# Reordering the start-up of the first two chunks on the tensor, scalar and vector engines, with separate schedules for picks and pair sums and a different PSUM target for the warm-up matmuls

A Trainium2 kernel in raw Bass, reviewed for correctness before it was run.

## The reference

~~~python
import numpy as np
import jax
import jax.numpy as jnp
def _softmax(x, axis=-1):
    return jax.nn.softmax(x, axis=axis)
def _gelu(x):
    return jax.nn.gelu(x, approximate=True)
def _silu(x):
    return jax.nn.silu(x)
def _sigmoid(x):
    return jax.nn.sigmoid(x)
def _layernorm(x, axis=-1, eps=1e-05):
    m = jnp.mean(x, axis=axis, keepdims=True)
    v = jnp.var(x, axis=axis, keepdims=True)
    return (x - m) / jnp.sqrt(v + eps)
def _scatter_add(tgt, idx, src, axis=0):
    return tgt.at[idx].add(src)
def _segment_sum(src, seg, n):
    return jax.ops.segment_sum(src, seg, n)
kernel_name = 'mk_dlrm_tower_d1_rec_r8_524a89'
def setup_inputs(seed: int=0):
    np.random.seed(seed)
    _w = jnp.asarray
    def _rec_inputs():
        import jax
        import jax.numpy as jnp
        _tk = jax.random.key(seed)
        dense_ctx = jax.random.normal(jax.random.fold_in(_tk, 190), (512, 16), jnp.float32)
        ids = jnp.stack([jax.random.randint(jax.random.fold_in(_tk, 200 + f), (512,), 0, v, jnp.int32) for f, v in enumerate([1250, 1250, 125000, 1250, 1250, 125000, 125000, 12500, 125000, 1000, 1000, 125000, 1000, 1250, 1000, 12500, 1250, 125000, 1000, 12500, 12500, 12500, 1000, 12500, 12500, 1000, 12500, 1000, 125000, 1000, 1000, 1250, 1000, 1250, 12500, 1250, 1250, 1000, 12500])], axis=1)
        tbl_0 = 0.05 * jax.random.normal(jax.random.fold_in(_tk, 500 + 0), (1250, 16), jnp.float32)
        tbl_1 = 0.05 * jax.random.normal(jax.random.fold_in(_tk, 500 + 1), (1250, 16), jnp.float32)
        tbl_2 = 0.05 * jax.random.normal(jax.random.fold_in(_tk, 500 + 2), (125000, 16), jnp.float32)
        tbl_3 = 0.05 * jax.random.normal(jax.random.fold_in(_tk, 500 + 3), (1250, 16), jnp.float32)
        tbl_4 = 0.05 * jax.random.normal(jax.random.fold_in(_tk, 500 + 4), (1250, 16), jnp.float32)
        tbl_5 = 0.05 * jax.random.normal(jax.random.fold_in(_tk, 500 + 5), (125000, 16), jnp.float32)
        tbl_6 = 0.05 * jax.random.normal(jax.random.fold_in(_tk, 500 + 6), (125000, 16), jnp.float32)
        tbl_7 = 0.05 * jax.random.normal(jax.random.fold_in(_tk, 500 + 7), (12500, 16), jnp.float32)
        tbl_8 = 0.05 * jax.random.normal(jax.random.fold_in(_tk, 500 + 8), (125000, 16), jnp.float32)
        tbl_9 = 0.05 * jax.random.normal(jax.random.fold_in(_tk, 500 + 9), (1000, 16), jnp.float32)
        tbl_10 = 0.05 * jax.random.normal(jax.random.fold_in(_tk, 500 + 10), (1000, 16), jnp.float32)
        tbl_11 = 0.05 * jax.random.normal(jax.random.fold_in(_tk, 500 + 11), (125000, 16), jnp.float32)
        tbl_12 = 0.05 * jax.random.normal(jax.random.fold_in(_tk, 500 + 12), (1000, 16), jnp.float32)
        tbl_13 = 0.05 * jax.random.normal(jax.random.fold_in(_tk, 500 + 13), (1250, 16), jnp.float32)
        tbl_14 = 0.05 * jax.random.normal(jax.random.fold_in(_tk, 500 + 14), (1000, 16), jnp.float32)
        tbl_15 = 0.05 * jax.random.normal(jax.random.fold_in(_tk, 500 + 15), (12500, 16), jnp.float32)
        tbl_16 = 0.05 * jax.random.normal(jax.random.fold_in(_tk, 500 + 16), (1250, 16), jnp.float32)
        tbl_17 = 0.05 * jax.random.normal(jax.random.fold_in(_tk, 500 + 17), (125000, 16), jnp.float32)
        tbl_18 = 0.05 * jax.random.normal(jax.random.fold_in(_tk, 500 + 18), (1000, 16), jnp.float32)
        tbl_19 = 0.05 * jax.random.normal(jax.random.fold_in(_tk, 500 + 19), (12500, 16), jnp.float32)
        tbl_20 = 0.05 * jax.random.normal(jax.random.fold_in(_tk, 500 + 20), (12500, 16), jnp.float32)
        tbl_21 = 0.05 * jax.random.normal(jax.random.fold_in(_tk, 500 + 21), (12500, 16), jnp.float32)
        tbl_22 = 0.05 * jax.random.normal(jax.random.fold_in(_tk, 500 + 22), (1000, 16), jnp.float32)
        tbl_23 = 0.05 * jax.random.normal(jax.random.fold_in(_tk, 500 + 23), (12500, 16), jnp.float32)
        tbl_24 = 0.05 * jax.random.normal(jax.random.fold_in(_tk, 500 + 24), (12500, 16), jnp.float32)
        tbl_25 = 0.05 * jax.random.normal(jax.random.fold_in(_tk, 500 + 25), (1000, 16), jnp.float32)
        tbl_26 = 0.05 * jax.random.normal(jax.random.fold_in(_tk, 500 + 26), (12500, 16), jnp.float32)
        tbl_27 = 0.05 * jax.random.normal(jax.random.fold_in(_tk, 500 + 27), (1000, 16), jnp.float32)
        tbl_28 = 0.05 * jax.random.normal(jax.random.fold_in(_tk, 500 + 28), (125000, 16), jnp.float32)
        tbl_29 = 0.05 * jax.random.normal(jax.random.fold_in(_tk, 500 + 29), (1000, 16), jnp.float32)
        tbl_30 = 0.05 * jax.random.normal(jax.random.fold_in(_tk, 500 + 30), (1000, 16), jnp.float32)
        tbl_31 = 0.05 * jax.random.normal(jax.random.fold_in(_tk, 500 + 31), (1250, 16), jnp.float32)
        tbl_32 = 0.05 * jax.random.normal(jax.random.fold_in(_tk, 500 + 32), (1000, 16), jnp.float32)
        tbl_33 = 0.05 * jax.random.normal(jax.random.fold_in(_tk, 500 + 33), (1250, 16), jnp.float32)
        tbl_34 = 0.05 * jax.random.normal(jax.random.fold_in(_tk, 500 + 34), (12500, 16), jnp.float32)
        tbl_35 = 0.05 * jax.random.normal(jax.random.fold_in(_tk, 500 + 35), (1250, 16), jnp.float32)
        tbl_36 = 0.05 * jax.random.normal(jax.random.fold_in(_tk, 500 + 36), (1250, 16), jnp.float32)
        tbl_37 = 0.05 * jax.random.normal(jax.random.fold_in(_tk, 500 + 37), (1000, 16), jnp.float32)
        tbl_38 = 0.05 * jax.random.normal(jax.random.fold_in(_tk, 500 + 38), (12500, 16), jnp.float32)
        _rk = jax.random.fold_in(_tk, 7)
        W_top1 = 0.05 * jax.random.normal(jax.random.fold_in(_tk, 801), (400, 512), jnp.float32)
        W_top2 = 0.0441942 * jax.random.normal(jax.random.fold_in(_tk, 802), (512, 256), jnp.float32)
        W_top3 = 0.0625 * jax.random.normal(jax.random.fold_in(_tk, 803), (256, 1), jnp.float32)
        b_top1 = jnp.zeros((512,), jnp.float32)
        b_top2 = jnp.zeros((256,), jnp.float32)
        return (dense_ctx, ids, tbl_0, tbl_1, tbl_2, tbl_3, tbl_4, tbl_5, tbl_6, tbl_7, tbl_8, tbl_9, tbl_10, tbl_11, tbl_12, tbl_13, tbl_14, tbl_15, tbl_16, tbl_17, tbl_18, tbl_19, tbl_20, tbl_21, tbl_22, tbl_23, tbl_24, tbl_25, tbl_26, tbl_27, tbl_28, tbl_29, tbl_30, tbl_31, tbl_32, tbl_33, tbl_34, tbl_35, tbl_36, tbl_37, tbl_38, W_top1, b_top1, W_top2, b_top2, W_top3)
    dense_ctx, ids, tbl_0, tbl_1, tbl_2, tbl_3, tbl_4, tbl_5, tbl_6, tbl_7, tbl_8, tbl_9, tbl_10, tbl_11, tbl_12, tbl_13, tbl_14, tbl_15, tbl_16, tbl_17, tbl_18, tbl_19, tbl_20, tbl_21, tbl_22, tbl_23, tbl_24, tbl_25, tbl_26, tbl_27, tbl_28, tbl_29, tbl_30, tbl_31, tbl_32, tbl_33, tbl_34, tbl_35, tbl_36, tbl_37, tbl_38, W_top1, b_top1, W_top2, b_top2, W_top3 = _rec_inputs()
    def _L0_rec_setup():
        import jax, jax.numpy as jnp
        import numpy as np
        M_FIELDS = 39
        EMB_D = 16
        UNITS = [128, 128, 128]
        BATCH = 256
        def _cin_forward(x, ws, bs):
            b, m, D = x.shape
            prev = x
            logit = []
            for k in range(len(ws)):
                h = prev.shape[1]
                z = jnp.einsum('bmd,bhd->bdmh', x, prev).reshape(b, D, m * h)
                t = jnp.einsum('bdc,co->bdo', z, ws[k]) + bs[k]
                t = jnp.transpose(t, (0, 2, 1))
                norm = jnp.sqrt(jnp.sum(t * t, axis=(-2, -1), keepdims=True))
                t = t / norm
                logit.append(t)
                prev = t
            return jnp.sum(jnp.concatenate(logit, axis=1), axis=-1)
        key = jax.random.key(seed)
        ks = jax.random.split(key, 4)
        x = jax.random.normal(ks[0], (BATCH, M_FIELDS, EMB_D), dtype=jnp.float32)
        w0 = jax.random.normal(ks[1], (M_FIELDS * M_FIELDS, UNITS[0]), dtype=jnp.float32) * 0.05
        w1 = jax.random.normal(ks[2], (UNITS[0] * M_FIELDS, UNITS[1]), dtype=jnp.float32) * 0.05
        w2 = jax.random.normal(ks[3], (UNITS[1] * M_FIELDS, UNITS[2]), dtype=jnp.float32) * 0.05
        b0 = jnp.zeros((UNITS[0],), dtype=jnp.float32)
        b1 = jnp.zeros((UNITS[1],), dtype=jnp.float32)
        b2 = jnp.zeros((UNITS[2],), dtype=jnp.float32)
        return {'x': x, 'w0': w0, 'w1': w1, 'w2': w2, 'b0': b0, 'b1': b1, 'b2': b2}
    _L0_rec_all = _L0_rec_setup()
    _L0_rec_in = {k: v for k, v in _L0_rec_all.items() if k in ('w0', 'w1', 'w2', 'b0', 'b1', 'b2')}
    del _L0_rec_all
    return {'dense_ctx': dense_ctx, 'ids': ids, 'tbl_0': tbl_0, 'tbl_1': tbl_1, 'tbl_2': tbl_2, 'tbl_3': tbl_3, 'tbl_4': tbl_4, 'tbl_5': tbl_5, 'tbl_6': tbl_6, 'tbl_7': tbl_7, 'tbl_8': tbl_8, 'tbl_9': tbl_9, 'tbl_10': tbl_10, 'tbl_11': tbl_11, 'tbl_12': tbl_12, 'tbl_13': tbl_13, 'tbl_14': tbl_14, 'tbl_15': tbl_15, 'tbl_16': tbl_16, 'tbl_17': tbl_17, 'tbl_18': tbl_18, 'tbl_19': tbl_19, 'tbl_20': tbl_20, 'tbl_21': tbl_21, 'tbl_22': tbl_22, 'tbl_23': tbl_23, 'tbl_24': tbl_24, 'tbl_25': tbl_25, 'tbl_26': tbl_26, 'tbl_27': tbl_27, 'tbl_28': tbl_28, 'tbl_29': tbl_29, 'tbl_30': tbl_30, 'tbl_31': tbl_31, 'tbl_32': tbl_32, 'tbl_33': tbl_33, 'tbl_34': tbl_34, 'tbl_35': tbl_35, 'tbl_36': tbl_36, 'tbl_37': tbl_37, 'tbl_38': tbl_38, 'W_top1': W_top1, 'b_top1': b_top1, 'W_top2': W_top2, 'b_top2': b_top2, 'W_top3': W_top3, 'L0_rec_w0': _L0_rec_in['w0'], 'L0_rec_w1': _L0_rec_in['w1'], 'L0_rec_w2': _L0_rec_in['w2'], 'L0_rec_b0': _L0_rec_in['b0'], 'L0_rec_b1': _L0_rec_in['b1'], 'L0_rec_b2': _L0_rec_in['b2']}
def reference(dense_ctx, ids, tbl_0, tbl_1, tbl_2, tbl_3, tbl_4, tbl_5, tbl_6, tbl_7, tbl_8, tbl_9, tbl_10, tbl_11, tbl_12, tbl_13, tbl_14, tbl_15, tbl_16, tbl_17, tbl_18, tbl_19, tbl_20, tbl_21, tbl_22, tbl_23, tbl_24, tbl_25, tbl_26, tbl_27, tbl_28, tbl_29, tbl_30, tbl_31, tbl_32, tbl_33, tbl_34, tbl_35, tbl_36, tbl_37, tbl_38, W_top1, b_top1, W_top2, b_top2, W_top3, L0_rec_w0, L0_rec_w1, L0_rec_w2, L0_rec_b0, L0_rec_b1, L0_rec_b2):
    import jax
    import jax.numpy as jnp
    def _L0_rec_ref(x, w0, w1, w2, b0, b1, b2):
        import jax, jax.numpy as jnp
        import numpy as np
        M_FIELDS = 39
        EMB_D = 16
        UNITS = [128, 128, 128]
        BATCH = 256
        def _cin_forward(x, ws, bs):
            b, m, D = x.shape
            prev = x
            logit = []
            for k in range(len(ws)):
                h = prev.shape[1]
                z = jnp.einsum('bmd,bhd->bdmh', x, prev).reshape(b, D, m * h)
                t = jnp.einsum('bdc,co->bdo', z, ws[k]) + bs[k]
                t = jnp.transpose(t, (0, 2, 1))
                norm = jnp.sqrt(jnp.sum(t * t, axis=(-2, -1), keepdims=True))
                t = t / norm
                logit.append(t)
                prev = t
            return jnp.sum(jnp.concatenate(logit, axis=1), axis=-1)
        return _cin_forward(x, [w0, w1, w2], [b0, b1, b2])
    e = jnp.stack([tbl_0[ids[:, 0]], tbl_1[ids[:, 1]], tbl_2[ids[:, 2]], tbl_3[ids[:, 3]], tbl_4[ids[:, 4]], tbl_5[ids[:, 5]], tbl_6[ids[:, 6]], tbl_7[ids[:, 7]], tbl_8[ids[:, 8]], tbl_9[ids[:, 9]], tbl_10[ids[:, 10]], tbl_11[ids[:, 11]], tbl_12[ids[:, 12]], tbl_13[ids[:, 13]], tbl_14[ids[:, 14]], tbl_15[ids[:, 15]], tbl_16[ids[:, 16]], tbl_17[ids[:, 17]], tbl_18[ids[:, 18]], tbl_19[ids[:, 19]], tbl_20[ids[:, 20]], tbl_21[ids[:, 21]], tbl_22[ids[:, 22]], tbl_23[ids[:, 23]], tbl_24[ids[:, 24]], tbl_25[ids[:, 25]], tbl_26[ids[:, 26]], tbl_27[ids[:, 27]], tbl_28[ids[:, 28]], tbl_29[ids[:, 29]], tbl_30[ids[:, 30]], tbl_31[ids[:, 31]], tbl_32[ids[:, 32]], tbl_33[ids[:, 33]], tbl_34[ids[:, 34]], tbl_35[ids[:, 35]], tbl_36[ids[:, 36]], tbl_37[ids[:, 37]], tbl_38[ids[:, 38]]], axis=1)
    z = _L0_rec_ref(e, L0_rec_w0, L0_rec_w1, L0_rec_w2, L0_rec_b0, L0_rec_b1, L0_rec_b2)
    z = z.reshape(z.shape[0], -1)
    h = jnp.concatenate([z, dense_ctx], axis=1)
    h = jnp.maximum(h @ W_top1 + b_top1, 0.0)
    h = jnp.maximum(h @ W_top2 + b_top2, 0.0)
    y = h @ W_top3
    return y
_drawn_inputs = setup_inputs
def setup_inputs(seed=0):
    import zlib
    import numpy as np
    out = dict(_drawn_inputs(seed))
    spreads = {'b_top1': (0.0, 0.1),
     'b_top2': (0.0, 0.1),
     'L0_rec_b0': (0.0, 0.1),
     'L0_rec_b1': (0.0, 0.1),
     'L0_rec_b2': (0.0, 0.1)}
    factors = {'tbl_0': 8.0,
     'tbl_1': 8.0,
     'tbl_2': 8.0,
     'tbl_3': 8.0,
     'tbl_4': 8.0,
     'tbl_5': 8.0,
     'tbl_6': 8.0,
     'tbl_7': 8.0,
     'tbl_8': 8.0,
     'tbl_9': 8.0,
     'tbl_10': 8.0,
     'tbl_11': 8.0,
     'tbl_12': 8.0,
     'tbl_13': 8.0,
     'tbl_14': 8.0,
     'tbl_15': 8.0,
     'tbl_16': 8.0,
     'tbl_17': 8.0,
     'tbl_18': 8.0,
     'tbl_19': 8.0,
     'tbl_20': 8.0,
     'tbl_21': 8.0,
     'tbl_22': 8.0,
     'tbl_23': 8.0,
     'tbl_24': 8.0,
     'tbl_25': 8.0,
     'tbl_26': 8.0,
     'tbl_27': 8.0,
     'tbl_28': 8.0,
     'tbl_29': 8.0,
     'tbl_30': 8.0,
     'tbl_31': 8.0,
     'tbl_32': 8.0,
     'tbl_33': 8.0,
     'tbl_34': 8.0,
     'tbl_35': 8.0,
     'tbl_36': 8.0,
     'tbl_37': 8.0,
     'tbl_38': 8.0,
     'L0_rec_w0': 5.954,
     'L0_rec_w1': 8.0,
     'L0_rec_w2': 8.0}
    for name, (base, spread) in spreads.items():
        noise = np.random.default_rng([zlib.crc32(name.encode()), seed]).standard_normal(out[name].shape)
        drawn = base * np.exp(spread * noise) if base else spread * noise
        out[name] = jnp.asarray(drawn.astype(out[name].dtype))
    for name, factor in factors.items():
        out[name] = (out[name] * factor).astype(out[name].dtype)
    return out
~~~

## The kernel before

This version passed the check below.

Parts that the change does not touch are left out, as marked.

~~~python
import concourse.bass as bass
import numpy as np
from concourse import mybir
from contextlib import ExitStack
FIELDS = 39
EMB = 16
BATCH = 512
UNITS = 128
TOP1, TOP2 = 512, 256
CB = 32
CHUNKS = BATCH // CB
ROWS = CB * EMB
COLS = 128
TILES = ROWS // COLS
GATHERS = 10
SLOT_FIELDS = 128 // CB
LAST_SLOTS = FIELDS * CB - (GATHERS - 1) * 128
OFFSETS = (FIELDS + 1) // 2
PER_TILE = 128 // FIELDS
PAIR_OFFSETS = list(range(2, OFFSETS))
PAIR_TILES = len(PAIR_OFFSETS) // PER_TILE
PAIR_ROWS = PER_TILE * FIELDS
EXTRA = 128 - PAIR_ROWS
EXTRA_PAIRS = [(0, 0, 1, FIELDS - 1), (2, 2 * EXTRA, 2 * EXTRA + 1, 2 * EXTRA - 1)]
SQUARES = PAIR_TILES
PAIR_GROUPS = [[0, 1], [2, 3], [4, 5], [6]]
NP = len(PAIR_GROUPS)
DIRECT = 2
EXAMPLES = 128 // FIELDS
DIRECT_GATHERS = -(-CB // EXAMPLES)
BATCHES = [(0, 4), (4, 8), (8, DIRECT_GATHERS)]
NB = len(BATCHES)
PICKS = PAIR_TILES + 2
SCRATCH_FIELDS = FIELDS + 5 * SLOT_FIELDS
DMA_SCRATCH = 4096
# ... lines 36 to 40 left out
PER_BANK = 4
A_BANKS = 5
BANKS = -(-FIELDS // PER_BANK)
D_BANKS = BANKS - A_BANKS
A_FIELDS = A_BANKS * PER_BANK - 1
D_FIELDS = FIELDS - A_FIELDS
ADDS = A_BANKS - 1
LEFT = (D_FIELDS - 3, D_FIELDS - 2)
TOTAL = (D_FIELDS - 4) % PER_BANK
MERGES = 3
A_RING, D_RING = 2, 3
SUMS = 5
LEAD = 7
PATTERN = ["D", "A"] * 5
JOBS = []
# ... lines 56 to 58 left out
NJ = len(JOBS)
JOB_AT = {j: n for n, j in enumerate(JOBS)}
def step_at(it, q):
    return JOB_AT[(1, it, q) if q < TILES else (2, it - 1, q - TILES)]
FINISHES = [(0, 0, None, None), (0, 1, (0, 3), (0, 16)), (1, 0, (step_at(1, 0), 3), (step_at(1, 1), 0))]
# ... lines 64 to 72 left out
FINISH_NO = {(k, c): f for f, (k, c, _, _) in enumerate(FINISHES)}
NORMS = [([(0, 0)], None, None, None), ([(0, 1)], (1, 1), (1, 0), (1, 4)),
         ([(1, 0)], (step_at(1, 1), 3), (step_at(1, 1), 1), (step_at(1, 1), 9))]
for _it in range(1, CHUNKS + 1):
    if _it < CHUNKS - 1:
        NORMS.append(([(0, _it + 1)], (step_at(_it, 4), 1), (step_at(_it, 4), 0), (step_at(_it, 4), 6)))
    _items = [(1, _it)] if _it < CHUNKS else []
    _items += [(2, _it - 2)] if _it >= 2 else []
    NORMS.append((_items, (step_at(_it, 5), 7), (step_at(_it, 5), 3), (step_at(_it, 6), 2)))
NORMS.append(([(2, CHUNKS - 1)], None, None, None))
HALVES_AT = {}
for _b, (_items, _, _, _at) in enumerate(NORMS):
    for _k, _c in _items:
        if _at and _k < 2:
            if _c == (1 if _k == 0 else 0):
                HALVES_AT[_k + 1, _c] = (1, 3) if _k == 0 else (step_at(1, 1), 4)
            else:
                HALVES_AT[_k + 1, _c] = (step_at(_c - 1, 5), 0) if _k == 0 else (step_at(_c, 6), 1)
NORM_NO = {item: b for b, (items, _, _, _) in enumerate(NORMS) for item in items}
PAIRS_AT, SQUARES_AT, PAIR_MATMULS_AT = {}, {}, {}
for _c in range(1, CHUNKS):
    _it = _c - 1
    if _c < DIRECT:
        continue
    if _it == 1:
        _made = [(step_at(_it, 1), 6), (step_at(_it, 1), 12), (step_at(_it, 1), 17), (step_at(_it, 2), 5)]
        _summed = {(step_at(_it, 1), 5): [0], (step_at(_it, 1), 8): [1], (step_at(_it, 2), 0): [2],
                   (step_at(_it, 2), 2): [3], (step_at(_it, 2), 4): [4], (step_at(_it, 2), 6): [5],
                   (step_at(_it, 2), 8): [6]}
    else:
        _first = (step_at(_it, 0), 2) if _it == 2 else (step_at(_it - 1, 7), 12)
        _made = [_first, (step_at(_it, 0), 12), (step_at(_it, 1), 12), (step_at(_it, 2), 5)]
        _summed = {(step_at(_it, 0), 5): [0], (step_at(_it, 0), 8): [1], (step_at(_it, 1), 1): [2],
                   (step_at(_it, 1), 4): [3], (step_at(_it, 2), 1): [4], (step_at(_it, 2), 4): [5],
                   (step_at(_it, 2), 8): [6]}
    SQUARES_AT[step_at(_it, 1), 3] = _c
    PAIRS_AT.update({at: (_c, p) for p, at in enumerate(_made)})
    PAIR_MATMULS_AT.update({at: (_c, tiles) for at, tiles in _summed.items()})
TURNS_AT = {((0, 4) if _c == 1 else (step_at(_c - 1, 3), 2)): _c for _c in range(1, CHUNKS)}
TURN_COPIES_AT = {((0, 2) if _c == 1 else (step_at(_c - 1, 3), 1)): _c for _c in range(1, CHUNKS)}
W_LOADS = {1: [(0, 16), (16, 28), (28, 39)], 2: [(0, 14), (14, 27), (27, 39)]}
W_PIECES = {1: [(0, 16), (16, 28), (28, 39)], 2: [(0, 7), (7, 14), (14, 21), (21, 27), (27, 33), (33, 39)]}
GATHER_STEPS = [(0, 2), (1, 2), (2, 2), (3, 1)]
W2_HIGH_AT = {(0, 4): 0, (1, 1): 1, (1, 2): 2, (1, 3): 3, (2, 1): 4, (2, 2): 5}
W2_LOW_AT = {(1, 4): 0, (1, 14): 1, (2, 6): 2, (2, 14): 3, (3, 10): 4, (4, 8): 5}
LEAD_BATCHES = {1: 1, 4: 2}
CTX_ROWS = 2 * 32 + EMB
CTX_STEP = step_at(5, 0)
TOP_AT = {(NJ - 1, 2): 0, (NJ - 1, 4): 1, (NJ - 1, 6): 2}
FEATURE_AT = [0, BATCH, 2 * BATCH + CB]
def cin_kernel(nc, first_in, idx_in, base_in, table, ctx_t, w0a, w0b, w1, w2, b0, b1, b2,
               w_top1, b_top1, w_top2, b_top2, w_top3, out):
    f32, f32r, i32 = mybir.dt.float32, mybir.dt.float32r, mybir.dt.int32
    ALU, ACT, AX = mybir.AluOpType, mybir.ActivationFunctionType, mybir.AxisListType
    F32_MAX = float(np.finfo(np.float32).max)
    scratch = nc.dram_tensor("x_scratch", [CHUNKS, SCRATCH_FIELDS * CB, EMB], f32, kind="Internal").ap()
    with ExitStack() as ctx:
        def sb(name, shape, dt=f32):
            return ctx.enter_context(nc.sbuf_tensor(name, shape, dt))
        def pb(name):
            return ctx.enter_context(nc.psum_tensor(name, [128, 512], f32))
        def sem(name):
            return ctx.enter_context(nc.semaphore(name))
        first_sb = sb("first_sb", [128, DIRECT * DIRECT_GATHERS + 1], i32)
        first_idx = sb("first_idx", [128, DIRECT * DIRECT_GATHERS], i32)
        ids_sb = sb("ids_sb", [128, CHUNKS * GATHERS], i32)
        base_sb = sb("base_sb", [128, GATHERS], i32)
        idx = sb("idx", [128, 2, GATHERS], i32)
        gathered = sb("gathered", [128, 2, GATHERS, EMB])
        x_pairs = sb("x_pairs", [128, PAIR_TILES + 2, ROWS])
        x_rot = x_pairs[:, 0:PAIR_TILES, :]
        x_reps = [x_pairs[:, PAIR_TILES + i, :] for i in range(2)]
        x_rep = x_reps[0]
        z0 = sb("z0", [128, PAIR_TILES + 1, ROWS])
        w0_sb = sb("w0_sb", [128, PAIR_TILES + 1, UNITS])
        z0s = sb("z0s", [PAIR_ROWS, ROWS], f32r)
        w0s = sb("w0s", [PAIR_ROWS, UNITS], f32r)
        low_rows = sb("low_rows", [128, 2])
        ones = sb("ones", [128, 128])
        identity = sb("identity", [128, 128])
        w_raw = {k: sb(f"w{k}_raw", [128, FIELDS, UNITS]) for k in (1, 2)}
        w_hi = {k: sb(f"w{k}_hi", [128, FIELDS, UNITS], f32r) for k in (1, 2)}
        w_lo = {k: sb(f"w{k}_lo", [128, FIELDS, UNITS], f32r) for k in (1, 2)}
        t = sb("t", [128, 3, ROWS])
        squares = sb("squares", [128, ROWS])
        dsum = sb("dsum", [128, 3, CB])
        ssq = sb("ssq", [128, 3, CB])
        root = sb("root", [128, 3, CB])
# ... lines 161 to 182 left out
        btop2_sb = sb("btop2_sb", [128, TOP2 // 128])
        top1_sb = w_raw[1][:, 0:12, :].rearrange("p (k a) u -> p k (a u)", k=3)
        top1c_raw = w_raw[1][0:CTX_ROWS, 12:16, :].rearrange("p a u -> p (a u)")
        ctx_raw = w_raw[1][0:CTX_ROWS, 16:20, :].rearrange("p a u -> p (a u)")
        top2_sb = w_raw[1][:, 20:28, :].rearrange("p (k a) u -> p k (a u)", k=TOP1 // 128)
        h1 = w_raw[2][:, 0:16, :].rearrange("p (k a) u -> p k (a u)", k=TOP1 // 128)
        y_sb = w_raw[2][0:1, 24:28, :].rearrange("p a u -> p (a u)")
        h2 = w_raw[2][:, 16:24, :].rearrange("p (k a) u -> p k (a u)", k=TOP2 // 128)
        bank_a = [pb(f"bank_a{n}") for n in range(A_RING)]
        bank_d = [pb(f"bank_d{n}") for n in range(D_RING)]
        acc0 = pb("acc0")
        turned = pb("turned")
        small = pb("small")
        norm2 = small[:, 0:3 * CB]
        x_turned = small[:, 3 * CB:3 * CB + TILES * (FIELDS + 1)]
        r = small[:, 256:256 + 3 * CB].rearrange("p (k b) -> p k b", b=CB)
        first_loaded = sem("first_loaded")
        first_made = sem("first_made")
# ... lines 201 to 261 left out
        PAIR_LOADS = [2 * PER_TILE + 3, 2 * PER_TILE + 3, PER_TILE, 0]
        R_STEPS = 4
        TOP_LOADS = 2 * 3 + 2
# ... lines 265 to 280 left out
        def pick_banks(c):
            return [bank_a[0], bank_a[1]] * (c == 0) + [bank_d[0], bank_d[1], bank_d[2], turned]
        def pick_bank(c, b, item):
            banks = pick_banks(c)
# ... lines 285 to 291 left out
        def load_rows(queue, c, p, to, first, dims):
            rows = scratch[c, :, :].rearrange("(m b) e -> m (b e)", b=CB)
            at = rows[first:first + 1, :]
            queue.dma_start(to, bass.AP(at.tensor, at.offset, dims + [[1, ROWS]])).then_inc(pairs_loaded[p], 16)
        def load_reps(queue, c, p):
            for kk in range(PER_TILE):
# ... lines 298 to 311 left out
        def load_raw(queue, k, part):
            lo, hi = W_LOADS[k][part]
            queue.dma_start(w_raw[k][:, lo:hi, :], raws[k][:, lo:hi, :]).then_inc(w_loaded[k][part], 16)
        def bdim(ap):
            return ap.rearrange("p (b e) -> p b e", e=EMB)
        def feature_columns(items):
# ... lines 318 to 321 left out
            assert len(steps) == 1
            return bass.AP(first.tensor, first.offset, [first.ap[0], [steps.pop(), len(items)], [1, CB]])
        block = ctx.enter_context(nc.Block())
        @block.gpsimd
        def _(pool):
# ... lines 327 to 359 left out
            def low(k, c):
                pool.wait_ge(prev_hi_made[k], c + 1)
                nc.gpsimd.tensor_tensor(out=prev_lo[k][:, c % 2, :], in0=prev[:, k - 1, :],
                                        in1=prev_hi[k][:, c % 2, :].bitcast(f32),
                                        op=ALU.subtract).then_inc(prev_lo_made[k], 1)
            nc.gpsimd.memset(ones[:, :], 1.0).then_inc(ones_made, 1)
            pool.wait_ge(ones_made, 1)
            nc.gpsimd.affine_select(out=identity[:, :], in_=ones[:, :], pattern=[[-1, 128]], base=0,
                                    channel_multiplier=1, compare_op=ALU.is_equal,
                                    fill=0.0).then_inc(identity_made, 1)
# ... lines 370 to 454 left out
        def _(act):
            def split_high(k, piece):
                lo, hi = W_PIECES[k][piece]
                part = [first <= lo < last for first, last in W_LOADS[k]].index(True)
                act.wait_ge(w_loaded[k][part], 16)
                nc.scalar.activation(w_hi[k][:, lo:hi, :], w_raw[k][:, lo:hi, :], ACT.Copy).then_inc(w_hi_made[k], 1)
            def scale_bank(at):
                n, a = divmod(at, A_BANKS)
# ... lines 463 to 474 left out
                for i in range(a_fields_of(a)):
                    op = nc.scalar.activation(to[:, i, :], bank_a[at % A_RING][:, i * UNITS:(i + 1) * UNITS], ACT.Copy,
                                              scale=x_of(c, q, a * PER_BANK + i))
                op.then_inc(a_scaled, 1)
            def copy_x(c):
# ... lines 480 to 482 left out
                nc.scalar.activation(x_col[:, c % 3, :, :], x_turned.rearrange("p (q m) -> p q m", m=FIELDS + 1),
                                     ACT.Copy).then_inc(x_col_made, 1)
            def make_reps(c, b):
                columns = batch_columns(b)
                for item in range(2):
# ... lines 488 to 491 left out
                    nc.scalar.activation(x_reps[item][:, columns], pick_bank(c, b, item)[:, columns],
                                         ACT.Copy).then_inc(reps_made, 1)
            def square_x(c, b=None):
                columns = slice(0, ROWS) if b is None else batch_columns(b)
                count = squares_by(c) if b is None else squares_by(c, b)
# ... lines 497 to 508 left out
            def finish(k, c):
# ... lines 510 to 513 left out
                    act.wait_ge(turn_done, JOB_AT[k, c, TILES - 1] + 1)
                ps = acc0 if k == 0 else turned
                if c:
                    if k < 2:
                        act.wait_ge(prev_made[k + 1], c)
                    else:
                        act.wait_ge(values_summed, FINISH_NO[k, c - 1] + 1)
                nc.scalar.activation(t[:, k, :], ps[:, :], ACT.Identity, bias=bias[:, k:k + 1]).then_inc(biased, 1)
                if f:
                    act.wait_ge(squares_summed, f)
                nc.scalar.activation(squares[:, :], ps[:, :], ACT.Square, bias=bias[:, k:k + 1]).then_inc(squared, 1)
            def roots(b):
                ks = [k for k, _ in NORMS[b][0]]
                act.wait_ge(norm_done, b + 1)
                if b:
                    act.wait_ge(r_step, b * R_STEPS)
                nc.scalar.activation(root[:, ks[0]:ks[-1] + 1, :],
                                     norm2[:, ks[0] * CB:(ks[-1] + 1) * CB].rearrange("p (k b) -> p k b", b=CB),
                                     ACT.Sqrt).then_inc(root_done, 1)
            def high(k, c):
                act.wait_ge(prev_made[k], c + 1)
                nc.scalar.activation(prev_hi[k][:, c % 2, :], prev[:, k - 1, :],
                                     ACT.Copy).then_inc(prev_hi_made[k], 1)
            act.dma_start(w0_sb[:, :, :], w0a).then_inc(w0_loaded, 16)
            act.dma_start(w0b_sb[:, :, :], w0b).then_inc(w0_loaded, 16)
            for k, b in enumerate((b0, b1, b2)):
                act.dma_start(bias[:, k:k + 1], b).then_inc(bias_loaded, 16)
            act.wait_ge(ids_loaded, 32)
            for part in range(len(W_LOADS[1])):
                load_raw(act, 1, part)
            act.dma_start(top3_sb[:, :], w_top3).then_inc(top_bias_loaded, 16)
            act.dma_start(btop1_sb[:, :], b_top1).then_inc(top_bias_loaded, 16)
            act.dma_start(btop2_sb[:, :], b_top2).then_inc(top_bias_loaded, 16)
            act.wait_ge(w0_loaded, 32)
            nc.scalar.activation(w0s[:, :], w0_sb[0:PAIR_ROWS, SQUARES, :], ACT.Copy).then_inc(w0s_hi_made, 1)
            for b in range(NB):
                split_high(1, b)
                make_reps(0, b)
                square_x(0, b)
            act.wait_ge(bias_loaded, 48)
            copy_x(0)
            finish(0, 0)
            make_reps(1, 0)
            square_x(1, 0)
            roots(0)
            high(1, 0)
            for at in range(LEAD):
                scale_bank(at)
                if at in LEAD_BATCHES:
                    make_reps(1, LEAD_BATCHES[at])
                    square_x(1, LEAD_BATCHES[at])
            for n in range(NJ):
                for a in range(A_BANKS):
                    scale_bank(A_BANKS * n + LEAD + a)
                    if (n, a) in W2_HIGH_AT:
                        split_high(2, W2_HIGH_AT[n, a])
                    if (n, a) in TURN_COPIES_AT:
                        copy_x(TURN_COPIES_AT[n, a])
                    if (n, a) in SQUARES_AT:
                        square_x(SQUARES_AT[n, a])
                    if (n, a) == (CTX_STEP, 1):
                        act.wait_ge(top_loaded, TOP_LOADS * 16)
                        nc.scalar.activation(ctx_sb[:, :], ctx_raw, ACT.Copy).then_inc(ctx_hi_made, 1)
                    if (n, a) == (CTX_STEP, 2):
                        nc.scalar.activation(top1c_sb[:, :], top1c_raw, ACT.Copy).then_inc(ctx_hi_made, 1)
                    for b, (_, _, at, _) in enumerate(NORMS):
                        if at == (n, a):
                            roots(b)
                    for k, c, at, _ in FINISHES:
                        if at == (n, a):
                            finish(k, c)
                    for item, at in HALVES_AT.items():
                        if at == (n, a):
                            high(*item)
            finish(2, CHUNKS - 1)
            roots(len(NORMS) - 1)
            act.wait_ge(top_bias_loaded, 3 * 16)
            tops = [acc0, bank_a[0], bank_a[1], bank_d[0]]
            for n in range(TOP1 // 128):
                act.wait_ge(h1_ps, n + 1)
                nc.scalar.activation(h1[:, n, :], tops[n][:, :], ACT.Relu,
                                     bias=btop1_sb[:, n:n + 1]).then_inc(h1_done, 1)
            for n in range(TOP2 // 128):
                act.wait_ge(h2_ps, n + 1)
                nc.scalar.activation(h2[:, n, :], bank_d[1 + n][:, :], ACT.Relu,
                                     bias=btop2_sb[:, n:n + 1]).then_inc(h2_done, 1)
            act.wait_ge(y_ps, 1)
            nc.scalar.copy(y_sb[:, :], turned[0:1, :]).then_inc(y_done, 1)
        @block.tensor
        def _(pe):
            def three_terms(bank, k, c, q, m, count):
                at = slice(q * COLS, (q + 1) * COLS)
                lo, hi = prev_lo[k][:, c % 2, at], prev_hi[k][:, c % 2, at]
                to = bank[:, 0:count * UNITS]
                w_h = w_hi[k][:, m:m + count, :].rearrange("p m u -> p (m u)")
                w_l = w_lo[k][:, m:m + count, :].rearrange("p m u -> p (m u)")
                nc.tensor.matmul(to, lo, w_h, start=True, stop=False)
                nc.tensor.matmul(to, hi, w_l, start=False, stop=False)
                return nc.tensor.matmul(to, hi, w_h, start=False, stop=True)
            def bank_for_act(at):
                n, a = divmod(at, A_BANKS)
# ... lines 615 to 624 left out
                if at >= A_RING:
                    pe.wait_ge(a_scaled, at - A_RING + 1)
                three_terms(bank_a[at % A_RING], k, c, q, a * PER_BANK, a_fields_of(a)).then_inc(a_ready, 1)
            def bank_for_dve(n, d):
                k, c, q = JOBS[n]
# ... lines 630 to 640 left out
            def turn_sums(n):
                k, c, q = JOBS[n]
                pe.wait_ge(merged, MERGES * (n + 1))
                if q == 0 and n >= TILES:
                    k, c, _ = JOBS[n - 1]
                    pe.wait_ge(squared, FINISH_NO[k, c] + 1)
                nc.tensor.transpose(turned[:, q * COLS:(q + 1) * COLS], sums[:, n % SUMS, TOTAL, :],
                                    identity[:, :]).then_inc(turn_done, 1)
            def turn_x(c):
# ... lines 650 to 653 left out
                if c:
                    pe.wait_ge(x_col_made, c)
                if begun["norms"]:
                    pe.wait_ge(h_ready, begun["norms"])
                begun["turns"] += 1
                for q in range(TILES):
                    op = nc.tensor.transpose(x_turned[:, q * (FIELDS + 1):(q + 1) * (FIELDS + 1)],
                                             x_rep[0:FIELDS + 1, q * COLS:(q + 1) * COLS],
                                             identity[0:FIELDS + 1, 0:FIELDS + 1])
                op.then_inc(x_turn_done, 1)
            def pair_matmul(c, tile, b=None):
                columns = slice(0, ROWS) if b is None else batch_columns(b)
                group = [p for p in range(NP) if tile in PAIR_GROUPS[p]][0]
                if tile == 0 and c:
                    pe.wait_ge(squared, FINISH_NO[0, c - 1] + 1)
                if b is not None:
                    pe.wait_ge(multiplied, multiplied_by(c, b, tile))
                elif tile == PAIR_GROUPS[group][0]:
                    pe.wait_ge(pairs_made, (c - DIRECT) * NP + group + 1)
                rows = tile_rows(tile)
                if tile == SQUARES:
                    op = nc.tensor.matmul(acc0[:, columns], w0s[:, :], z0s[:, columns], start=False, stop=True)
                    if b in (None, NB - 1):
                        op.then_inc(pairs_summed, 1)
                else:
                    nc.tensor.matmul(acc0[:, columns], w0_sb[0:rows, tile, :], z0[0:rows, tile, columns],
                                     start=(tile == 0), stop=False)
            def norms(b):
                items = NORMS[b][0]
                ks = [k for k, _ in items]
                pe.wait_ge(squares_summed, max(FINISH_NO[item] for item in items) + 1)
                if b:
                    pe.wait_ge(h_ready, b)
                pe.wait_ge(x_col_made, begun["turns"])
                begun["norms"] += 1
                nc.tensor.matmul(norm2[:, ks[0] * CB:(ks[-1] + 1) * CB], ones[:, :],
                                 ssq[:, ks[0]:ks[-1] + 1, :].rearrange("p k b -> p (k b)"),
                                 start=True, stop=True).then_inc(norm_done, 1)
            def pick(c, b):
                columns = batch_columns(b)
                x = apart[:, c, :, :, :].rearrange("p s b e -> p (s b e)")
                pe.wait_ge(set_apart, c * NB + b + 1)
                for item in range(PICKS):
                    since = b * PICKS + item - len(pick_banks(c))
                    if since >= 0:
                        pe.wait_ge(*pick_taken(c, since // PICKS, since % PICKS))
                    rows = 128 if item < 2 else tile_rows(item - 2)
                    nc.tensor.matmul(pick_bank(c, b, item)[0:rows, columns], turns[:, item, 0:rows], x[:, columns],
                                     start=True, stop=True).then_inc(picked, 1)
            def sum_pairs(c, b):
                for tile in range(PAIR_TILES + 1):
                    pair_matmul(c, tile, b)
            def keep_busy(count):
                for _ in range(count):
                    nc.tensor.matmul(small[:, :], ones[:, :], w_raw[1][:, 0:4, :].rearrange("p m u -> p (m u)"),
                                     start=True, stop=True)
            begun = {"turns": 0, "norms": 0}
            pe.wait_ge(identity_made, 1)
            pe.wait_ge(w_loaded[1][0], 16)
            keep_busy(3)
            pe.wait_ge(turns_made, 2 * PICKS - 2)
            pick(0, 0)
            pe.wait_ge(w0_folded, 1)
            pe.wait_ge(w0s_made, 1)
            sum_pairs(0, 0)
            pick(0, 1)
            sum_pairs(0, 1)
            pick(0, 2)
            turn_x(0)
            sum_pairs(0, 2)
            pick(1, 0)
            norms(0)
            sum_pairs(1, 0)
            for at in range(LEAD):
                bank_for_act(at)
                if at in LEAD_BATCHES:
                    pick(1, LEAD_BATCHES[at])
                    sum_pairs(1, LEAD_BATCHES[at])
            N1, N2 = TOP1 // 128, TOP2 // 128
            tops = [acc0, bank_a[0], bank_a[1], bank_d[0]]
            feats = [(top1c_sb, ctx_sb[:, :])] + \
                    [(top1_sb[:, k, :], h[:, FEATURE_AT[k]:FEATURE_AT[k] + BATCH]) for k in range(3)]
            def top1(n, k):
                w, x = feats[k]
                return nc.tensor.matmul(tops[n][:, :], w[:, n * 128:(n + 1) * 128], x, start=(k == 0), stop=(k == 3))
            for n in range(NJ):
                d = a = 0
                for place, whose in enumerate(PATTERN):
                    if whose == "D":
                        bank_for_dve(n, d)
                        d += 1
                    else:
                        bank_for_act(A_BANKS * n + LEAD + a)
                        a += 1
                    if place == 5 and n:
                        turn_sums(n - 1)
                    if (n, place) in TOP_AT:
                        pe.wait_ge(top_loaded, TOP_LOADS * 16)
                        pe.wait_ge(ctx_made, 2)
                        pe.wait_ge(h_ready, len(NORMS) - 2)
                        pe.wait_ge(squared, FINISH_NO[0, CHUNKS - 1] + 1)
                        top1(0, TOP_AT[n, place])
                    if (n, place) in TURNS_AT:
                        turn_x(TURNS_AT[n, place])
                    if (n, place) in PAIR_MATMULS_AT:
                        c, tiles = PAIR_MATMULS_AT[n, place]
                        for tile in tiles:
                            pair_matmul(c, tile)
                    for b, (_, at, _, _) in enumerate(NORMS):
                        if at == (n, place):
                            norms(b)
            pe.wait_ge(a_scaled, A_BANKS * NJ)
            for k in range(3):
                top1(1, k)
            turn_sums(NJ - 1)
            for k in range(3):
                top1(2, k)
            norms(len(NORMS) - 1)
            pe.wait_ge(d_added, NJ * D_FIELDS)
            for k in range(3):
# ... lines 774 to 778 left out
            for k in range(N1):
                pe.wait_ge(h1_done, k + 1)
                for n in range(N2):
                    mm = nc.tensor.matmul(bank_d[1 + n][:, :], top2_sb[:, k, n * 128:(n + 1) * 128], h1[:, k, :],
                                          start=(k == 0), stop=(k == N1 - 1))
                    if k == N1 - 1:
                        mm.then_inc(h2_ps, 1)
            for k in range(N2):
                pe.wait_ge(h2_done, k + 1)
                mm = nc.tensor.matmul(turned[0:1, :], top3_sb[:, k:k + 1], h2[:, k, :],
                                      start=(k == 0), stop=(k == N2 - 1))
            mm.then_inc(y_ps, 1)
        @block.vector
        def _(dve):
            def split_low(k, piece):
                lo, hi = W_PIECES[k][piece]
                dve.wait_ge(w_hi_made[k], piece + 1)
                nc.vector.tensor_tensor(out=w_lo[k][:, lo:hi, :], in0=w_raw[k][:, lo:hi, :],
                                        in1=w_hi[k][:, lo:hi, :].bitcast(f32),
                                        op=ALU.subtract).then_inc(w_lo_made[k], 1)
            def low_squares(c, b=None):
                columns = slice(0, ROWS) if b is None else batch_columns(b)
                dve.wait_ge(squares_hi_made, squares_by(c) if b is None else squares_by(c, b))
                return nc.vector.scalar_tensor_tensor(
                    out=z0s[:, columns], in0=z0s[:, columns].bitcast(f32), scalar=low_rows[0:PAIR_ROWS, 0:1],
                    in1=z0[0:PAIR_ROWS, SQUARES, columns], op0=ALU.mult, op1=ALU.add)
            def apart_batch(c, b):
                first, last = BATCHES[b]
                dve.wait_ge(direct_gathered[c][b], 16 * (last - first))
# ... lines 808 to 810 left out
                nc.vector.tensor_tensor(out=apart[:, c, first:last, :, :],
                                        in0=direct[:, c, first:last, :].unsqueeze(2).to_broadcast(shape),
                                        in1=example_of[0:PAIR_ROWS, :].unsqueeze(1).unsqueeze(3).to_broadcast(shape),
                                        op=ALU.mult).then_inc(set_apart, 1)
            def multiply_batch(c, b):
                columns = batch_columns(b)
                if c:
# ... lines 818 to 913 left out
                nc.vector.tensor_tensor(out=bdim(prev[:, k - 1, :]), in0=bdim(t[:, k - 1, :]),
                                        in1=r[:, k - 1, :].unsqueeze(2).to_broadcast([128, CB, EMB]),
                                        op=ALU.mult).then_inc(prev_made[k], 1)
            nc.vector.memset(lows_of[:, :], 0.0).then_inc(lows_of_made, 1)
            dve.wait_ge(lows_of_made, 1)
            nc.vector.memset(lows_of[64:96, 0:1], -1.0).then_inc(lows_of_made, 1)
            nc.vector.memset(lows_of[32:64, 1:2], -1.0).then_inc(lows_of_made, 1)
            dve.wait_ge(identity_made, 1)
            nc.vector.tensor_reduce(example_of[0:PAIR_ROWS, :],
                                    identity[0:PAIR_ROWS, 0:PAIR_ROWS].rearrange("p (b m) -> p b m", m=FIELDS),
                                    AX.X, ALU.add).then_inc(example_made, 1)
            nc.vector.tensor_tensor(out=twice[:, 0:FIELDS], in0=identity[0:PAIR_ROWS, 0:FIELDS],
                                    in1=identity[0:PAIR_ROWS, FIELDS:2 * FIELDS], op=ALU.add).then_inc(twice_made, 1)
            dve.wait_ge(twice_made, 1)
            for half in (1, 0):
                nc.vector.tensor_tensor(out=twice[:, half * FIELDS:(half + 1) * FIELDS], in0=twice[:, 0:FIELDS],
                                        in1=identity[0:PAIR_ROWS, 2 * FIELDS:3 * FIELDS],
                                        op=ALU.add).then_inc(twice_made, 1)
                dve.wait_ge(twice_made, 3 - half)
            def turned_by(first, dims):
                at = twice[:, first:]
                return bass.AP(at.tensor, at.offset, [at.ap[0]] + dims)
            for item in range(PICKS):
                first, step = (0, 0) if item < 2 else (PAIR_OFFSETS[PER_TILE * (item - 2)], 1)
                nc.vector.tensor_copy(turns[:, item, 0:PAIR_ROWS].rearrange("p (k m) -> p k m", m=FIELDS),
                                      turned_by(first, [[step, PER_TILE], [1, FIELDS]])).then_inc(turns_made, 1)
            for p, (tile, fields, *partners) in enumerate(EXTRA_PAIRS):
                for item, first in [(p, fields)] + [(2 + tile + i, partner) for i, partner in enumerate(partners)]:
                    nc.vector.tensor_copy(turns[:, item, PAIR_ROWS:128],
                                          turned_by(first, [[2, EXTRA]])).then_inc(turns_made, 1)
            dve.wait_ge(w0_loaded, 32)
            nc.vector.tensor_tensor(out=w0_sb[:, 0:PAIR_TILES, :], in0=w0_sb[:, 0:PAIR_TILES, :],
                                    in1=w0b_sb[:, :, :], op=ALU.add).then_inc(w0_folded, 1)
            dve.wait_ge(w0s_hi_made, 1)
            dve.wait_ge(low_rows_set, 4)
            nc.vector.scalar_tensor_tensor(out=w0s[:, :], in0=w0s[:, :].bitcast(f32), scalar=low_rows[0:PAIR_ROWS, 1:2],
                                           in1=w0_sb[0:PAIR_ROWS, SQUARES, :], op0=ALU.mult,
                                           op1=ALU.add).then_inc(w0s_made, 1)
            for b in range(NB):
                apart_batch(0, b)
                multiply_batch(0, b)
            split_low(1, 0)
            apart_batch(1, 0)
            sum_values(0, 0)
            sum_squares(0, 0)
            multiply_batch(1, 0)
            for step in range(R_STEPS):
                reciprocal_step(0, step)
            make_prev(0, 1, 0)
            dve.wait_ge(prev_hi_made[1], 1)
            nc.vector.tensor_tensor(out=prev_lo[1][:, 0, :], in0=prev[:, 0, :], in1=prev_hi[1][:, 0, :].bitcast(f32),
                                    op=ALU.subtract).then_inc(prev_lo_made[1], 1)
            features(0)
            apart_batch(1, 1)
            split_low(1, 1)
            multiply_batch(1, 1)
            split_low(1, 2)
            apart_batch(1, 2)
            multiply_batch(1, 2)
            def clear_ctx():
                dve.wait_ge(w_lo_made[1], len(W_PIECES[1]))
                nc.vector.memset(w_raw[1][0:96, 12:20, :], 0.0).then_inc(ctx_cleared, 1)
            def split_ctx(at):
                dve.wait_ge(ctx_hi_made, at + 1)
                dve.wait_ge(lows_of_made, 3)
                out, raw = ((ctx_sb, ctx_raw), (top1c_sb, top1c_raw))[at]
                nc.vector.scalar_tensor_tensor(out=out[:, :], in0=out[:, :].bitcast(f32),
                                               scalar=lows_of[0:CTX_ROWS, at:at + 1], in1=raw,
                                               op0=ALU.mult, op1=ALU.add).then_inc(ctx_made, 1)
            for n in range(NJ):
                for u in range(D_FIELDS):
                    if (n, u) == (4, 0):
                        clear_ctx()
                    if n == CTX_STEP and u in (12, 16):
                        split_ctx((u - 12) // 4)
                    add_field(n, u)
                    if u == LEFT[1]:
                        merge(n, 0)
                        merge(n, 1)
                    if u == 0 and n:
                        merge(n - 1, 2)
                    for b, (items, _, _, at) in enumerate(NORMS):
                        if at and at[0] == n:
                            since = u - at[1]
                            if since in (0, 1, 2, 3):
                                reciprocal_step(b, since)
                            prevs = [(k + 1, c) for k, c in items if k < 2]
                            if since in (4, 5) and since - 4 < len(prevs):
                                make_prev(b, *prevs[since - 4])
                            if since == 6:
                                features(b)
                    for k, c, _, at in FINISHES:
                        if at == (n, u):
                            sum_values(k, c)
                        if at and at == (n, u - 3):
                            sum_squares(k, c)
                    if (n, u) in W2_LOW_AT:
                        split_low(2, W2_LOW_AT[n, u])
                    if (n, u) in PAIRS_AT:
                        make_pairs(*PAIRS_AT[n, u])
# ... lines 1014 to 1019 left out
def kernel(**inputs):
# ... lines 1021 to 1032 left out
    def direct_slots(ids, starts):
# ... lines 1034 to 1036 left out
        return lay(np.concatenate([a, np.tile(starts, EXAMPLES)[:, None].astype(a.dtype)], axis=1))
# ... lines 1038 to 1079 left out
    args = [nc.dram_tensor(f"in_{name}", a.shape, mybir.dt.from_np(a.dtype), kind="ExternalInput").ap()
            for name, a in arrays.items()]
    args.append(nc.dram_tensor("scores", (1, BATCH), mybir.dt.float32, kind="ExternalOutput").ap())
# ... lines 1083 to 1086 left out
~~~

## The change

The change shortens the path from chunk 0's pair sums to the first second-layer matmuls. Norm, root, reciprocal and `prev` of chunk 0 now stand, each on its own engine, ahead of chunk 1's `pick(1, 0)`, `make_reps(1, 0)` and `multiply_batch(1, 0)`. Chunk 1's picks and pair sums are split into `LEAD_PICKS` and `LEAD_SUMS` and interleaved with the lead banks, so each sum follows its pick at a distance. Two more warm-up matmuls keep the PE busy while it waits for the norm, and they write `bank_a[0]` because `small` then holds `x_turned`.

~~~diff
--- before.py
+++ after.py
@@ -114,9 +114,10 @@
 W_PIECES = {1: [(0, 16), (16, 28), (28, 39)], 2: [(0, 7), (7, 14), (14, 21), (21, 27), (27, 33), (33, 39)]}
 GATHER_STEPS = [(0, 2), (1, 2), (2, 2), (3, 1)]
 W2_HIGH_AT = {(0, 4): 0, (1, 1): 1, (1, 2): 2, (1, 3): 3, (2, 1): 4, (2, 2): 5}
 W2_LOW_AT = {(1, 4): 0, (1, 14): 1, (2, 6): 2, (2, 14): 3, (3, 10): 4, (4, 8): 5}
-LEAD_BATCHES = {1: 1, 4: 2}
+LEAD_PICKS = {1: 1, 4: 2}
+LEAD_SUMS = {1: 0, 3: 1, 6: 2}
 CTX_ROWS = 2 * 32 + EMB
 CTX_STEP = step_at(5, 0)
 TOP_AT = {(NJ - 1, 2): 0, (NJ - 1, 4): 1, (NJ - 1, 6): 2}
 FEATURE_AT = [0, BATCH, 2 * BATCH + CB]
@@ -552,17 +553,17 @@
                 square_x(0, b)
             act.wait_ge(bias_loaded, 48)
             copy_x(0)
             finish(0, 0)
+            roots(0)
+            high(1, 0)
             make_reps(1, 0)
             square_x(1, 0)
-            roots(0)
-            high(1, 0)
             for at in range(LEAD):
                 scale_bank(at)
-                if at in LEAD_BATCHES:
-                    make_reps(1, LEAD_BATCHES[at])
-                    square_x(1, LEAD_BATCHES[at])
+                if at in LEAD_PICKS:
+                    make_reps(1, LEAD_PICKS[at])
+                    square_x(1, LEAD_PICKS[at])
             for n in range(NJ):
                 for a in range(A_BANKS):
                     scale_bank(A_BANKS * n + LEAD + a)
                     if (n, a) in W2_HIGH_AT:
@@ -704,9 +705,9 @@
                 for tile in range(PAIR_TILES + 1):
                     pair_matmul(c, tile, b)
             def keep_busy(count):
                 for _ in range(count):
-                    nc.tensor.matmul(small[:, :], ones[:, :], w_raw[1][:, 0:4, :].rearrange("p m u -> p (m u)"),
+                    nc.tensor.matmul(bank_a[0][:, :], ones[:, :], w_raw[1][:, 0:4, :].rearrange("p m u -> p (m u)"),
                                      start=True, stop=True)
             begun = {"turns": 0, "norms": 0}
             pe.wait_ge(identity_made, 1)
             pe.wait_ge(w_loaded[1][0], 16)
@@ -720,16 +721,17 @@
             sum_pairs(0, 1)
             pick(0, 2)
             turn_x(0)
             sum_pairs(0, 2)
+            keep_busy(2)
+            norms(0)
             pick(1, 0)
-            norms(0)
-            sum_pairs(1, 0)
             for at in range(LEAD):
                 bank_for_act(at)
-                if at in LEAD_BATCHES:
-                    pick(1, LEAD_BATCHES[at])
-                    sum_pairs(1, LEAD_BATCHES[at])
+                if at in LEAD_SUMS:
+                    sum_pairs(1, LEAD_SUMS[at])
+                if at in LEAD_PICKS:
+                    pick(1, LEAD_PICKS[at])
             N1, N2 = TOP1 // 128, TOP2 // 128
             tops = [acc0, bank_a[0], bank_a[1], bank_d[0]]
             feats = [(top1c_sb, ctx_sb[:, :])] + \
                     [(top1_sb[:, k, :], h[:, FEATURE_AT[k]:FEATURE_AT[k] + BATCH]) for k in range(3)]
@@ -952,21 +954,21 @@
             for b in range(NB):
                 apart_batch(0, b)
                 multiply_batch(0, b)
             split_low(1, 0)
-            apart_batch(1, 0)
             sum_values(0, 0)
             sum_squares(0, 0)
-            multiply_batch(1, 0)
+            apart_batch(1, 0)
             for step in range(R_STEPS):
                 reciprocal_step(0, step)
             make_prev(0, 1, 0)
             dve.wait_ge(prev_hi_made[1], 1)
             nc.vector.tensor_tensor(out=prev_lo[1][:, 0, :], in0=prev[:, 0, :], in1=prev_hi[1][:, 0, :].bitcast(f32),
                                     op=ALU.subtract).then_inc(prev_lo_made[1], 1)
             features(0)
+            multiply_batch(1, 0)
+            split_low(1, 1)
             apart_batch(1, 1)
-            split_low(1, 1)
             multiply_batch(1, 1)
             split_low(1, 2)
             apart_batch(1, 2)
             multiply_batch(1, 2)
~~~

## The check

The check is the build for the chip, then a run in the instruction-level simulator with its race detector on. The run must end, and the outputs must be finite and agree with the reference within bounds. The ways it can end:

A. it passes
B. a data race: two accesses to the same memory (SBUF, PSUM or DRAM) that nothing orders, a PSUM bank conflict among them
C. a semaphore race: a wait that different increments can meet, or an increment or clear that is not ordered with a wait and can change what the wait sees
D. deadlock or hang: instructions wait on each other for ever, whether the build finds the cycle, the simulator stops, or the run times out
E. NaN or inf turns up in an output or on the way
F. wrong values: finite, but they differ from the reference by more than the check allows
G. a read of memory that was never written or still holds another tile's data, or an access out of bounds
H. the build refuses the kernel: no space, an operand or instruction that the hardware rules do not allow, or a check of the builder such as low-precision accumulation
I. the chip stops the program with an error

## The review, before the run

Constants used below: `PAIR_TILES` = 6, `PICKS` = 8, `NB` = 3, `A_RING` = 2, `LEAD` = 7. Chunk 0 picks rotate over six banks (a0, a1, d0, d1, d2, turned). Chunk 1 picks rotate over four (d0, d1, d2, turned).

**`keep_busy(2)` into `bank_a[0]`.** This place deserves the least trust, because the function now runs in the middle of live work. The spacing in `since` implies that bank a0 holds chunk 0 picks 0, 6, 12 and 18. Pick 18 is batch 2, item 2, which is tile 0 and is read by the DVE. Just before, `sum_pairs(0, 2)` executes `pe.wait_ge(multiplied, multiplied_by(c, b, tile))` for tile 0 and for every later tile. ACT's read of pick 0 was awaited through `pick_taken` before pick 6. No reader of a0 remains, so there is neither a race nor a bank collision. `bank_for_act(0)` then overwrites the bank with `start=True` on the same in-order engine.

**Operands of those matmuls.** `ones` and `w_raw[1][:, 0:4, :]` were awaited at the start. The later overwrite of that region is the top-layer load. `norms(0)` follows `keep_busy(2)` on PE. Its `norm_done` leads through `roots(0)` and `reciprocal_step` to `split_low(1, 2)`, the third `w_lo_made[1]`, and `clear_ctx`. A load gated there is ordered, but the gate itself is in omitted lines.

**`small`.** The warm-up no longer writes it. `x_turned` is 160 columns, all written by the four transposes. `norms(0)` writes columns 0:32, and `roots(0)` reads just those. `norms(0)` waits `x_col_made` >= 1 before clearing the bank's written bits. `turn_x(1)` still waits `h_ready` >= 1, so DVE's use of `r` is finished by then. Nothing visible relied on the old full-bank write.

**Cycle check up to the norm.** PE `norms(0)` needs `squares_summed` 1 and `x_col_made` 1. Both follow `sum_pairs(0, 2)` with no chunk 1 work in between. ACT then runs `roots(0)` and `high(1, 0)`. DVE runs the reciprocals, `make_prev`, the low part and `features(0)`. None of these needs a chunk 1 pick.

**`pick(1, 0)`.** It needs `set_apart` 4, and `apart_batch(1, 0)` is still the fourth call, now before the reciprocals. Items 4 and 5 need ACT `make_reps(1, 0)`, after `high(1, 0)`. Items 6 and 7 need DVE tiles 0 and 1, after `features(0)`. Both are reachable.

**Lead loop on PE.** The order is banks 0 and 1, sum 0, pick 1, banks 2 and 3, sum 1, bank 4, pick 2, banks 5 and 6, sum 2.
- Bank 2 needs `a_scaled` 1, which ACT reaches after `square_x(1, 0)`.
- Pick 1 needs `make_reps(1, 1)`, after `scale_bank(1)`, and `apart_batch(1, 1)`, after `multiply_batch(1, 0)`.
- Bank 4 covers fields 16 to 18 and so needs the second low weight piece. DVE issues `split_low(1, 1)` before it needs pick 1.
- Bank 4 also needs `a_scaled` 3, and bank 6 needs `a_scaled` 5. ACT reaches `scale_bank(4)` before it needs pick 2.

**Ring hand-over.** `sum_pairs(1, 2)` sits at `at` = 6, the last lead index. Its waits on `multiplied` drain the d banks and `turned` before the first `bank_for_dve`. The first four chunk 1 picks have no `pick_taken` wait and rely on `sum_pairs(0, 2)`, as before.

**`acc0`.** Each batch still accumulates tiles 0 to 6 without another `acc0` group in between. `sum_pairs(1, 0)` still waits `squared` >= 1. `pairs_summed` still rises once per chunk.

**Counts.** The order of the `pick` calls among themselves, and likewise of the `apart_batch`, `multiply_batch`, `make_reps`, `square_x` and `split_low` calls, is unchanged, so every cumulative threshold keeps its meaning.

**SBUF reuse.** `make_reps(1, 0)` still follows `finish(0, 0)`, hence chunk 0's multiplies and `turn_x(0)`. `apart` is indexed by chunk.

**Numerics.** No arithmetic, operand shape or dtype in the result path changes.

What remains is omitted code: a surviving use of `LEAD_BATCHES`, or a Pool or DMA wait coupled to the later `sum_pairs(1, 2)`.

Chances: A 0.89, B 0.04, C 0.01, D 0.03, E 0.005, F 0.01, G 0.005, H 0.01, I 0.00.

Forecast: A

## The result

The version passed the check. It also gave the right result on a Trainium2 chip.

## An earlier try

An earlier version of this change failed with a data race:

~~~text
PsumBankConflict: PSUM bank conflict (core 0): PE WRITE(small) and the earlier Activation READ(small) both use PSUM bank 7, partitions 0-31, and nothing orders them: the earlier instruction is Activation instruction #28 and engine PE is only synchronized with Activation instructions through #27. Two engines may not access one 2048-byte PSUM bank within the same 32-partition quadrant at the same time, reads included and whether or not their bytes overlap (here partitions 0-127 on Activation and 0-127 on PE): the bank is one single-ported RAM per partition and the hardware does not arbitrate. On trn2 the NEFF runs to completion and NRT reports TRAINIUM_NC_ERROR_TYPE_PSUM_COLLISION (NRT_EXEC_COMPLETED_WITH_ERR, code 1004), a colliding read can return corrupted data and a colliding Activation or DVE write is mostly dropped; measured for every pairing of a PE write, an Activation read or write and a DVE read or write in one block, clean across quadrants and across banks. Order the two with a semaphore wait, or put them on different banks. (neuron-cc's scheduler fences such pairs, in a pass concourse does not run; Tile serializes the accesses to each PSUM bank.)
[cut]
~~~

From that version to this one:

~~~diff
--- before.py
+++ after.py
@@ -700,19 +700,19 @@
                         pe.wait_ge(*pick_taken(c, since // PICKS, since % PICKS))
                     rows = 128 if item < 2 else tile_rows(item - 2)
                     nc.tensor.matmul(pick_bank(c, b, item)[0:rows, columns], turns[:, item, 0:rows], x[:, columns],
                                      start=True, stop=True).then_inc(picked, 1)
             def sum_pairs(c, b):
                 for tile in range(PAIR_TILES + 1):
                     pair_matmul(c, tile, b)
             def keep_busy(count):
                 for _ in range(count):
-                    nc.tensor.matmul(small[:, :], ones[:, :], w_raw[1][:, 0:4, :].rearrange("p m u -> p (m u)"),
+                    nc.tensor.matmul(bank_a[0][:, :], ones[:, :], w_raw[1][:, 0:4, :].rearrange("p m u -> p (m u)"),
                                      start=True, stop=True)
             begun = {"turns": 0, "norms": 0}
             pe.wait_ge(identity_made, 1)
             pe.wait_ge(w_loaded[1][0], 16)
             keep_busy(3)
             pe.wait_ge(turns_made, 2 * PICKS - 2)
             pick(0, 0)
             pe.wait_ge(w0_folded, 1)
             pe.wait_ge(w0s_made, 1)
~~~

## Which parts matter

Each of these was run through the same check:

- the change without its part at lines 708 to 708 (from `nc.tensor.matmul(small[:, :], ones[:, :], w_raw[1][:, 0:4, :].rearrang`) of the kernel before: failed with a data race ("PsumBankConflict: PSUM bank conflict (core 0): PE WRITE(small) and the earlier Activation READ(small) both use PSUM bank 7, partitions 0-31, and nothing orders them: the earlier instruction is Activation instruction #28 and engine PE is only synchronized with Activation instructions through #27. Two engines may not access one 2048-byte PSUM bank within the same 32-partition quadrant at the same time, reads included and whether or not their bytes overlap (here partitions 0-127 on Activation and 0-127 on PE): the bank is one single-ported RAM per partition")

## Why

**The warm-up target decides the result.** `keep_busy(2)` now runs on PE after `sum_pairs(0, 2)` and before `norms(0)`. At that point the `x_turned` columns of `small` hold the output of `turn_x(0)`, and ACT's `copy_x(0)` may still be reading them. PE's direct wait on that read is `pe.wait_ge(x_col_made, begun["turns"])`, and it stands inside `norms(0)`, after `keep_busy(2)`.

Two runs show this. The earlier try kept `small[:, :]` as the target and failed with a PSUM bank conflict: a PE write to `small` against an earlier Activation read of `small`, with PE synchronized one ACT instruction short. The change without its part at line 708, which by the printed diffs is the same code, failed with the same message.

The read must be `copy_x(0)`. The only other ACT read of `small` shown nearby is `roots(0)`, which waits on `norm_done`, and `norms(0)` raises that later in PE order. The instruction number was not counted out, because parts of the ACT code are left out.

Separate columns would not have helped. The Trainium skill's page "PSUM — Partial Sum Buffer" says two engines may not touch one bank within a 32-partition quadrant at the same time, reads included. Here the warm-up wrote the whole bank, so an early write could also have replaced `x_turned` before it was copied. That consequence was not run.

**Why `bank_a[0]` is free.** Chunk 0 makes 3 × 8 = 24 picks over six banks, so by the rotation that `since` implies, `bank_a[0]` takes picks 0, 6, 12 and 18. Pick 18 is batch 2, item 2, which is tile 0. `sum_pairs(0, 2)` passes `pe.wait_ge(multiplied, multiplied_by(c, b, tile))` before `keep_busy(2)` starts. The next writer, `bank_for_act(0)`, is on PE as well, and `three_terms` begins with `start=True`. The opening `keep_busy(3)` comes before any pick, so that bank has no reader yet.

**Later use of `small`.** `norms(0)` waits for `x_col_made`. The next PE writers, `turn_x(1)` and the following `norms`, wait for `h_ready`, which protects the DVE work on `r`.

**The moves on the three engines fit together.** Three shown orders fit each other:
- PE issues `norms(0)`, then `pick(1, 0)`.
- ACT issues `roots(0)` and `high(1, 0)`, then `make_reps(1, 0)`.
- DVE issues the reciprocal steps, `make_prev` and `features(0)`, then `multiply_batch(1, 0)`.

Two slips would probably have closed a cycle (neither was run, and some waits are in left-out lines).

With PE's old order and ACT's new one, `pick(1, 0)` stands before `norms(0)`. Its item 4 waits for ACT to take item 0. ACT's `make_reps(1, 0)` stands after `roots(0)`, which waits for the `norm_done` that PE has not reached.

With DVE's old order and ACT's new one, `multiply_batch(1, 0)` stands before `make_prev`. It would wait for the copies from `make_reps(1, 0)`. On ACT those stand after `high(1, 0)`, which waits for `prev_made[1]`, raised by that later `make_prev`.

**The lead schedule.** `LEAD_SUMS` places the three sums at 1, 3 and 6, and `range(LEAD)` reaches 6, so all three are issued. Each sum follows its own pick: `pick(1, 0)` precedes the loop, pick 1 follows sum 0 at 1, and pick 2 stands at 4. The order of the calls that raise each shown counter is kept within its engine, so the cumulative thresholds still mean the same batches.

**Not settled.** No run isolates the reorderings or the two schedules. Nothing shown says whether the change is faster.

## On a chip

The simulator pass left open whether the kernel would also be right on silicon, and the stated result on a Trainium2 chip answers that. It says nothing about whether the two extra matmuls keep the PE clock up: the Trainium skill's page "TensorE: Matmul & The Clock Gate" ties the clock to recent activity in a free-running window, and no timing is shown.

## The review in hindsight

The forecast was right, and the decisive step was the one the review trusted least. It followed `bank_a[0]` through picks 0, 6, 12 and 18, found its last reader covered by the `multiplied` waits in `sum_pairs(0, 2)`, and saw that the next writer is on PE too. The runs confirm that the choice of bank decides between a pass and a conflict.

There is one real imprecision. The cycle check says of `squares_summed` and `x_col_made` that "Both follow `sum_pairs(0, 2)`". `x_col_made` comes from `copy_x(0)`, which needs `turn_x(0)`, and that stands before `sum_pairs(0, 2)`; no shown line orders the copy against the sums. The order that matters is the copy before `keep_busy(2)`: no PE wait gives it, which is why `small` failed as the target. The review's finding of no cycle up to the norm does not depend on this. The review notes that the warm-up no longer writes `small`, but does not say that the old target would have raced with `copy_x(0)`.

## What to carry to other kernels

When a filler or warm-up instruction is moved or called a second time, treat its output as a real write: list every engine that may still be reading or writing that PSUM bank at the new place, and for each find what orders it before the filler, for another engine most often a wait that stands before the filler. Check too that no value or open accumulation group in the bank is still needed, and that the bank's next user is ordered after the filler. A wait in the next routine comes too late. Check the whole bank per quadrant rather than the columns, and prefer a bank whose last user on another engine the filler's engine has already waited for.
